# A change to a kernel

A Trainium2 kernel in raw Bass. Each change is traced through the code before it is run; then its result is given, and at the end why.

## The inputs

From the reference program:

~~~python
kernel_name = 'mk_seq_preln_d1_jaxref_r8_c625b3'
~~~

The reference program's inputs, by name, type and shape:

~~~text
L0_attn_x: float32 [4, 1024, 256]
L0_attn_Wqa: float32 [256, 64]
L0_attn_Wqb: float32 [64, 3072]
L0_attn_Wkva: float32 [256, 128]
L0_attn_Wkvb: float32 [64, 4096]
L0_attn_Wout: float32 [2048, 256]
L0_ffn_gate_w: float32 [64, 256]
L0_ffn_mask_up_w: float32 [8, 256, 8]
L0_ffn_gate_proj_w: float32 [8, 176, 256]
L0_ffn_up_proj_w: float32 [8, 176, 256]
L0_ffn_down_proj_w: float32 [8, 256, 176]
L0_ffn_inv_map: int32 [8, 8]
~~~

## The kernel

This version passes the check below. Parts that the changes do not touch are left out, as marked.

~~~python
import numpy as np
import concourse.bass as bass
from concourse import mybir
from contextlib import ExitStack
F32 = mybir.dt.float32
F32R = mybir.dt.float32r
BF16 = mybir.dt.bfloat16
I32 = mybir.dt.int32
ALU = mybir.AluOpType
ACT = mybir.ActivationFunctionType
AX = mybir.AxisListType
B, N, D = 4, 1024, 256
# ... lines 13 to 15 left out
P = 128
KC = D // P
NT = N // P
PAIRS = H // 2
# ... lines 20 to 22 left out
G, GS, I, E, TOPK = 8, 8, 176, 64, 8
# ... lines 24 to 26 left out
GB = 2 * P
QC = 512
NC2 = N // QC
PW = [[(4 * c + j + 1) * P for j in range(4)] for c in range(NC2)]
POFF = [[sum(PW[c][:j]) for j in range(4)] for c in range(NC2)]
# ... lines 32 to 43 left out
    def next(self):
        self.n += 1
        return self.tensor[:, self.n:self.n + 1]
# ... lines 47 to 65 stand in the diff
        vareps, rstd = sb("vareps", [P, 2, NT]), sb("rstd", [P, 2, NT])
        nmean, shift, minus_half = sb("minus_mean", [P, 2, NT]), sb("shift", [P, 2, NT]), sb("p_minus_half", [P, 4])
        spot_v = Spots(sb("spot_v", [1, 64]))
        ps = ctx.enter_context(nc.psum_tensor("wps", [P, 8, 512], F32))
# ... lines 70 to 72 left out
        kq_stored, wq_stored = [sem("even_keys_stored"), sem("odd_keys_stored")], sem("wq_stored")
        bn_done, epsilon, root = sem("statistics_of_tile"), sem("epsilon_added"), sem("root_done")
        DONE = {kind: sem("p_" + kind) for kind in
                ("stats_done", "scale_ready", "x_normal", "xT_ps", "xT_high", "xT_low", "in_high", "in_low", "proj_ps",
# ... lines 77 to 83 stand in the diff
        def RS(b, g):
            return ("scale_ready", b, g)
        def NM(b, g):
            return ("x_normal", b, g)
        def TX(b, k, g):
            return ("xT_ps", b, k, g)
        def XH(b, k, g):
            return ("xT_high", b, k, g)
        def XL(b, k, g):
            return ("xT_low", b, k, g)
        def PJ(b, c, w):
            return ("proj_ps", b, c, w)
        def QH_(b, c):
            return ("xq_high", b, c)
        def QL(b, c):
            return ("xq_low", b, c)
        def R1(b, c):
            return ("k_rotated", b, c)
        def R2(b, c):
            return ("k_turned", b, c)
        def KA(b, c):
            return ("k_added", b, c)
        def KH(b, c):
            return ("k_high", b, c)
        def KL(b, c):
            return ("k_low", b, c)
        def TV(b):
            return ("values_ps", b)
        def VO(b):
            return ("values_done", b)
        def PR(i):
            return ("prod_ps", i)
        def PH(i):
            return ("prod_high", i)
        def PL(i):
            return ("prod_low", i)
        def RH():
            return ("rope_high",)
        def RL():
            return ("rope_low",)
        def INH():
            return ("in_high",)
        def INL():
            return ("in_low",)
        def TH():
            return ("turned_high",)
        def TL():
            return ("turned_low",)
        def QM(a):
            return ("proj_ps", 0, 0, "m", a)
        def QT():
            return ("proj_ps", 0, 0, "t")
        def U1(a):
            return ("u_rotated", a)
        def U2(a):
            return ("u_turned", a)
# ... lines 140 to 143 left out
        def UL(a):
            return ("u_low", a)
        BATCHES = [2, 3, 0, 1]
        HEADS = list(range(4, H)) + [0, 1, 2, 3]
        TENSOR = [TX(2, 0, 0), TX(2, 0, 1), TX(2, 1, 1), TX(2, 1, 0), PJ(2, 1, "q"), PJ(2, 1, "k"), TX(3, 0, 0), PJ(2,
# ... lines 149 to 154 left out
        VECTOR = [ST(2, 0), ST(2, 1), ST(3, 0), XL(2, 0, 0), ST(3, 1), INL(), XL(2, 0, 1), XL(2, 1, 1), XL(2, 1, 0),
                  QL(2, 1), R2(2, 1), XL(3, 0, 0), XL(3, 1, 0), R1(2, 0), R1(2, 1), R2(2, 0), XL(3, 1, 1), QL(2, 0),
                  XL(3, 0, 1), R2(3, 0), QL(3, 0), ST(0, 0), RL(), R1(3, 0), R2(3, 1), QL(3, 1), ST(0, 1), PL(0),
                  XL(0, 0, 0), XL(0, 1, 0), PL(12), PL(2), PL(4), R1(3, 1), TL(), ST(1, 0), XL(0, 0, 1), XL(0, 1, 1),
                  PL(6), PL(11), ST(1, 1), PL(7), R1(0, 0), PL(13), R2(0, 0), QL(0, 0), QL(0, 1), R2(0, 1), XL(1, 1,
                  0), R1(0, 1), XL(1, 0, 0), U1(0), U2(0), PL(3), PL(1), XL(1, 0, 1), U2(1), U1(1), XL(1, 1, 1), R2(1,
                  0), QL(1, 0), R1(1, 0), PL(5), PL(9), PL(8), R1(1, 1), R2(1, 1), PL(10), PL(14), QL(1, 1), PL(15)]
        SCALAR = [INH(), NM(2, 0), XH(2, 0, 0), NM(2, 1), XH(2, 0, 1), XH(2, 1, 1), NM(3, 0), XH(2, 1, 0), QH_(2, 1),
                  NM(3, 1), XH(3, 0, 0), XH(3, 1, 0), XH(3, 0, 1), XH(3, 1, 1), QH_(2, 0), QH_(3, 0), KH(2, 0), KH(2,
                  1), RH(), VO(2), TH(), QH_(3, 1), NM(0, 0), PH(0), PH(2), KH(3, 0), XH(0, 0, 0), XH(0, 1, 0),
                  PH(12), PH(4), NM(0, 1), XH(0, 1, 1), XH(0, 0, 1), PH(11), PH(6), PH(7), QH_(0, 0), NM(1, 0), QH_(0,
                  1), PH(13), VO(3), XH(1, 1, 0), KH(3, 1), NM(1, 1), XH(1, 0, 0), PH(1), XH(1, 0, 1), PH(3), KH(0,
                  0), KH(0, 1), XH(1, 1, 1), PH(8), PH(5), UH(0), QH_(1, 0), VO(0), PH(9), UH(1), QH_(1, 1), PH(10),
                  PH(14), KH(1, 0), PH(15), KH(1, 1), VO(1)]
        POOL = [RS(2, 0), RS(2, 1), RS(3, 0), RS(3, 1), KA(2, 0), KA(2, 1), KL(2, 0), RS(0, 0), KA(3, 0), RS(0, 1),
                KL(2, 1), KL(3, 0), RS(1, 0), KA(3, 1), RS(1, 1), KL(3, 1), KA(0, 0), KA(0, 1), UA(0), KL(0, 0), KL(0,
                1), UA(1), UL(0), KA(1, 0), UL(1), KA(1, 1), KL(1, 0), KL(1, 1)]
        COUNT = {}
        for order in (TENSOR, VECTOR, SCALAR, POOL):
            for x in order:
                COUNT[x] = 1 + sum(1 for y in COUNT if y[0] == x[0])
        def done(x):
            return DONE[x[0]], COUNT[x]
        def turn(b):
            return BATCHES.index(b)
        def before(b, n=1):
            return BATCHES[turn(b) - n] if turn(b) >= n else None
        SHARE_T = [x for x in TENSOR if x[0] in ("xT_ps", "values_ps")]
        SHARE_PJ = [x for x in TENSOR if x[0] == "proj_ps"]
        SHARE_PR = [x for x in TENSOR if x[0] == "prod_ps"]
        def bank(x):
            if x in SHARE_T:
                return 2 + SHARE_T.index(x) % 2
# ... lines 188 to 202 stand in the diff
            return w[:, :, part, a * P:a * P + ROPE]
        def turned(part, h):
# ... lines 205 to 207 left out
        def early_low(eng, x):
# ... lines 209 to 213 left out
            return eng.tensor_tensor(t.ql[:, a, 0:QC], u_rot1[:, a, :], t.qh[:, a, 0:QC].bitcast(F32), ALU.subtract)
        WQ_PARTS = [(t.wqs, slice(0, 2)), (wq, slice(2, PAIRS))]
        @block.sync
        def _(sp):
# ... lines 218 to 224 left out
            def load_in():
                sp.dma_start(raw_in[:], ins["W_in"]).then_inc(in_loaded, 16)
            def load_tables():
                sp.dma_start(t.cosT[:], ins["cos"]).then_inc(tables_loaded, 16)
                sp.dma_start(t.sinT[:], ins["sin"]).then_inc(tables_loaded, 16)
            def load_rope():
                sp.dma_start(raw_pe[:], ins["Wqb_rope"]).then_inc(rope_loaded, 16)
            def load_heads(n):
                sp.dma_start(heads[:, 4 * n:4 * n + 4, :], ins["heads"][:, 4 * n:4 * n + 4, :]).then_inc(heads_loaded[n], 16)
            def load_out(n):
                h = HEADS[4 * n]
                sp.dma_start(wout[:, h:h + 4, :], ins["Wout"].rearrange("(h p) n -> p h n", p=P)[:, h:h + 4, :])\
                    .then_inc(heads_loaded[n], 16)
            def store_keys(b):
                for x in [f(b, c) for c in range(NC2) for f in (KL, QL)] + [VO(b)]:
                    sp.wait_ge(*done(x))
                for n, keys in enumerate((t.kTh, t.kTl, t.xq)):
                    sp.dma_start(t.kq_dram[b - 2, :, n, :], keys[:, b % 2, :].bitcast(F32)).then_inc(kq_stored[b % 2], 16)
                sp.dma_start(t.v_dram[b].rearrange("(t p) d -> p t d", p=P), t.v32[:, b % 2]).then_inc(kq_stored[b % 2], 16)
            def store_values(b):
                sp.wait_ge(*done(VO(b)))
                sp.dma_start(t.v_dram[b].rearrange("(t p) d -> p t d", p=P), t.v32[:, b % 2]).then_inc(t.values_stored, 16)
            def store_wq(pair):
                for h in (2 * pair, 2 * pair + 1):
                    sp.wait_ge(*done(PL(HEADS.index(h))))
                sp.dma_start(t.wq_dram[pair], wq[:, pair - 2].bitcast(F32)).then_inc(wq_stored, 16)
            load_x(2, (0,))
            sp.dma_start(t.ident[:], ins["ident"]).then_inc(ident_loaded, 16)
# ... lines 253 to 267 left out
            sp.dma_start(t.mask[:, N - P:N], ins["mask"]).then_inc(t.mask_loaded, 16)
            for b in (2, 3):
                store_keys(b)
# ... lines 271 to 277 stand in the diff
        def _(pe):
            def transpose_x(x):
                _, b, k, g = x
# ... lines 281 to 285 left out
            def queries(x):
                pe.wait_ge(*done(QL(0, 0)))
# ... lines 288 to 290 left out
                else:
                    a = x[4]
                    pe.wait_ge(*done(RL()))
                    pe.wait_ge(*done(PL(HEADS.index(a))))
                    weights = [t.wqs[:, 0, wp, a * P:(a + 1) * P] for wp in range(2)]
                for wp in range(2):
                    last = mm(nc, ps[:, bank(x), :], weights[wp], t.xq[:, 0, 0:QC], wp == 0, wp == 1)
                return last
            def project(x):
# ... lines 300 to 302 left out
                for k in (0, 1):
                    pe.wait_ge(*done(XL(b, k, c)))
                pe.wait_ge(*done(INL()))
                s, which = turn(b) % 2, 0 if w == "q" else 1
                for k in range(KC):
                    for n, (wp, xp) in enumerate(((0, xTh), (0, xTl), (1, xTh))):
                        last = mm(nc, ps[:, bank(x), :], w_in[:, wp, which, k, :], xp[:, s, k, c * QC:(c + 1) * QC],
                                  k == 0 and n == 0, k == KC - 1 and n == 2)
                return last
            def transpose_values(x):
                _, b = x
                for c in range(NC2):
                    pe.wait_ge(*done(R1(b, c)))
                for i in range(NT):
                    last = nc.tensor.transpose(ps[:, bank(x), i * RANK:(i + 1) * RANK],
                                               rot1[64:128, i // 4, (i % 4) * P:(i % 4 + 1) * P],
# ... lines 319 to 326 left out
            job = {"xT_ps": transpose_x, "proj_ps": project, "values_ps": transpose_values, "prod_ps": products}
            pe.wait_ge(ident_loaded, 16)
            for x in TENSOR:
# ... lines 330 to 332 left out
        @block.scalar
        def _(act):
            def in_high(x):
# ... lines 336 to 344 left out
            def input_high(x):
# ... lines 346 to 350 left out
                return nc.scalar.copy(xTh[:, turn(b) % 2, k, g * QC:(g + 1) * QC], ps[:, bank(TX(b, k, g)), :])
            def saved(b):
                if b < 2:
                    act.wait_ge(kq_stored[b % 2], 64)
            def query_input(x):
# ... lines 356 to 358 left out
                return nc.scalar.copy(t.xq[0:64, b % 2, c * QC:(c + 1) * QC], ps[0:64, bank(PJ(b, c, "q")), :])
# ... lines 360 to 369 left out
            def products_high(x):
                i = x[1]
                h, at = HEADS[i], bank(PR(i))
# ... lines 373 to 376 left out
            def rope_high(x):
# ... lines 378 to 382 left out
            def turned_high(x):
# ... lines 384 to 400 left out
        def _(dve):
# ... lines 402 to 424 left out
            def key_rotated(x):
# ... lines 426 to 428 left out
                if turn(b) >= 1:
                    dve.wait_ge(*done(TV(before(b))))
                    dve.wait_ge(*done(KL(before(b), c)))
# ... lines 432 to 441 left out
            def products_low(x):
                i = x[1]
                h, at = HEADS[i], bank(PR(i))
# ... lines 445 to 450 left out
            def rope_low(x):
# ... lines 452 to 482 left out
        def _(pool):
            def scale(x):
                _, b, g = x
                n, at = COUNT[x], (slice(None), b % 2, slice(4 * g, 4 * g + 4))
                pool.wait_ge(*done(ST(b, g)))
                nc.gpsimd.tensor_scalar(vareps[at], aggr[at][:, :, 1], EPS, None, ALU.add).then_inc(epsilon, 1)
                nc.gpsimd.tensor_scalar(nmean[at], aggr[at][:, :, 0], -1.0, None, ALU.mult)
                pool.wait_ge(epsilon, n)
                nc.gpsimd.tensor_tensor(rstd[at], vareps[at], minus_half[:], ALU.pow).then_inc(root, 1)
                pool.wait_ge(root, n)
                return nc.gpsimd.tensor_tensor(shift[at], nmean[at], rstd[at], ALU.mult)
            def key_sum(x):
                _, b, c = x
                pool.wait_ge(*done(R1(b, c)))
                pool.wait_ge(*done(R2(b, c)))
# ... lines 498 to 504 left out
            def early_sum(x):
                a = x[1]
                pool.wait_ge(*done(U1(a)))
                pool.wait_ge(*done(U2(a)))
# ... lines 509 to 527 left out
def router_state(t, ins, sb, sem):
# ... lines 529 to 550 left out
    t.xn_ready, t.xT_ps, t.xT_h, t.xT_l = sem("f_xn_ready"), sem("f_xT_ps"), sem("f_xT_h"), sem("f_xT_l")
# ... lines 552 to 562 left out
def early_experts(nc, t):
    with ExitStack() as ctx:
        def sb(name, shape, dt=F32):
            return ctx.enter_context(nc.sbuf_tensor(name, shape, dt))
# ... lines 567 to 578 left out
def load_experts(nc, t, ins, q, pieces):
    for (a, b), raw in list(zip(PIECES[q], t.raw[q]))[pieces]:
        nc.sync.dma_start(raw, ins["gate_up"][:, q * WORDS[0] + a:q * WORDS[0] + b]).then_inc(t.gu_loaded[q], 16)
# ... lines 582 to 591 left out
    for m, at in [(10, GB)] + [(5, GB + 96)] if q else [(4, GB)]:
# ... lines 593 to 602 left out
        for g, m, first, width, at in mask_windows(q):
# ... lines 604 to 617 left out
def mask_spread(nc, t, q):
# ... lines 619 to 621 left out
    for m in (5, 6, 7, 8, 9, 10) if q else range(5):
        for g, rows, _ in MEMBERS[m]:
            row = slice(32 * (g % 4), 32 * (g % 4) + 32)
            if m in MIXED:
                at = GB + 96 if m == 5 else GB
# ... lines 627 to 645 left out
def first_quad_low(nc, t, n):
    (a, b), raw = PIECES[0][n], t.raw[0][n]
    nc.vector.wait_ge(t.first_high, FIRST_QUAD.index(n) + 1)
    nc.vector.tensor_tensor(t.wtl[0][:, a:b], raw, t.wth[0][:, a:b].bitcast(F32), ALU.subtract).then_inc(t.first_low, 1)
def load_router(nc, t, ins):
    nc.sync.dma_start(t.x2[0][:], t.x2_dram.rearrange("b (t p) d -> b p t d", p=P)[0][:, 0:HT, :])\
        .then_inc(t.x2_loaded[0], 16)
    nc.sync.dma_start(t.gw_raw[:], ins["gate_w"]).then_inc(t.r_loaded, 16)
    nc.sync.dma_start(t.hl_sign[:], ins["hl_sign"]).then_inc(t.r_loaded, 16)
    nc.sync.dma_start(t.eid[:], ins["eid"]).then_inc(t.r_loaded, 16)
    nc.sync.dma_start(t.inv_raw[:], ins["inv_map"].partition_broadcast(P)).then_inc(t.r_loaded, 16)
# ... lines 657 to 662 left out
def router_tensor(nc, t, H, part, bank):
    pe = nc.tensor
    if part in (0, 1):
# ... lines 666 to 674 left out
        last.then_inc(t.xT_ps, 1)
# ... lines 676 to 707 left out
def router_scalar(nc, t, H, part, bank):
    act = nc.scalar
    if part in (0, 1):
        act.wait_ge(t.xT_ps, 2 * H + part + 1)
# ... lines 712 to 813 left out
    pool.tensor_tensor(t.rstd[:], t.vareps[:], t.minus_half[:], ALU.pow).then_inc(t.rs, 1)
def router_norm(nc, t, H, i):
    nc.gpsimd.wait_ge(t.rs, H + 1)
# ... lines 817 to 828 stand in the diff
        pT[1] = sb("pT_second", [P, 2, BLOCKS[1], 4 * S32])
        acc = sb("acc", [P, 2, NT, D])
        o32 = sb("o32", [P, NC2, QC])
        oh, ol = sb("oh", [P, N], F32R), sb("ol", [P, N], F32R)
        rot2 = sb("rot2", [64, 2, QC])
# ... lines 834 to 836 left out
        linv_b = sb("linv_b", [P, 2, QC])
        banks = ctx.enter_context(nc.psum_tensor("aps", [P, 8, 512], F32))
# ... lines 839 to 850 left out
        l_cleared = sem("inverses_cleared")
        l_kept = [sem("inverses_0_kept"), sem("inverses_1_kept")]
        l_sb = [sem("inverses_0_in_sbuf"), sem("inverses_1_in_sbuf")]
# ... lines 854 to 860 stand in the diff
            return ("q", c, a)
        def S(c, a, j):
            return ("s", c, a, j)
# ... lines 864 to 897 left out
        TENSOR = [Q(1, 1), Q(1, 0), S(0, 0, 3), S(0, 1, 1), S(0, 0, 0), PV(1, 0), PV(1, 1), S(0, 1, 3), S(0, 0, 2),
# ... lines 899 to 901 left out
        VECTOR = [MAX(0, 1, 1), MAX(0, 0, 0), MAX(0, 0, 3), MAX(0, 0, 2), MAX(0, 0, 1), TURN(0, 0, 3), MAX(0, 1, 3),
# ... lines 903 to 907 left out
        SCALAR = [RAW(1, 1), RAW(1, 0), EXP(0, 1, 1), EXP(0, 0, 0), EXP(0, 0, 3), EXP(0, 0, 1), EXP(0, 0, 2),
# ... lines 909 to 911 left out
        POOL = [ROT(1, 1), ROT(1, 0), LOW(1, 1), LOW(1, 0), ROT(0, 0), ROT(0, 1), OLOW(1), LOW(0, 1), LOW(0, 0),
# ... lines 913 to 937 left out
        AFTER_EXPERTS = [x for x in VECTOR if x[0] == "max" and x[1] == 1][2]
        def R(part):
            return ("router", part)
        LAST = B * PAIRS
# ... lines 942 to 966 left out
        BODIES = range(LAST + 1)
# ... lines 968 to 982 left out
        COUNT, KINDS = {}, {}
# ... lines 984 to 995 left out
        def last_of(kind, c, pair):
# ... lines 997 to 1006 left out
        def banks_of(x, r):
            if x[0] == "p":
                return range(OB, OB + 4)
            return range(bank_of(x, r), bank_of(x, r) + (2 if x[0] == "s" and x[1] == 1 else 1))
        def takes_banks(x):
            return x[0] in ("s", "q", "y", "router", "mask") or x[0] == "p" and x[2] == 0
        USERS = {bank: [(x, r) for r in BODIES for x in tensor_body(r) if takes_banks(x) and bank in banks_of(x, r)]
# ... lines 1014 to 1024 left out
        def rotate(eng, x, r):
# ... lines 1026 to 1029 left out
            eng.tensor_tensor(rot2[:, k, :], rot2[:, k, :], t.sinT[:, cols], ALU.mult).then_inc(q_turned, 1)
            eng.tensor_tensor(rot1[0:64, k, :], rot1[0:64, k, :], t.cosT[0:64, cols], ALU.mult).then_inc(q_turned, 1)
            eng.wait_ge(q_turned, 2 * n)
            eng.tensor_tensor(rot1[0:64, k, :], rot1[0:64, k, :], rot2[:, k, :], ALU.add).then_inc(q_add, 1)
        def query_low(eng, x, r):
# ... lines 1035 to 1037 left out
            eng.tensor_tensor(ql[:, a, cols], rot1[:, rot_slot(x, r), :], qh[:, a, cols].bitcast(F32),
# ... lines 1039 to 1042 left out
        @block.sync
        def _(sp):
# ... lines 1045 to 1057 left out
            def swap(x, r):
                k = rot_slot(x, r)
                sp.wait_ge(q_raw, count(of("raw", x), r))
                sp.dma_start(rot2[0:32, k, :], rot1[32:64, k, :]).then_inc(q_swapped[k], 16)
                sp.dma_start(rot2[32:64, k, :], rot1[0:32, k, :]).then_inc(q_swapped[k], 16)
            def load_wq(pair):
                sp.dma_start(t.wqs[:, pair % 2].bitcast(F32), t.wq_dram[pair % PAIRS]).then_inc(wq_loaded[pair % 2], 16)
            def queries_of_second_half(pair):
                sp.wait_ge(q_ps, max(at_pair(Q(1, a), pair) for a in range(2)))
            def scores_of(pair):
                sp.wait_ge(s_ready, max(last_of("s", c, pair) for c in range(NC2)))
            def load_keys(b, n, half):
                keys, cols = (t.kTh, t.kTl, t.xq)[n], slice(half * QC, (half + 1) * QC)
# ... lines 1071 to 1081 left out
            def all_added(pair):
                for c in range(NC2):
                    sp.wait_ge(y_added, last_of("acc", c, pair))
            def after_job(r, n):
                b, k = divmod(r, PAIRS)
# ... lines 1087 to 1105 left out
                if 1 <= b and r < LAST and n in (5, 6) and k in (1, 2):
                    if n == 5:
                        all_added(PAIRS * b - 1)
# ... lines 1109 to 1112 left out
                if r == LAST - PAIRS:
                    if n == 1:
                        sp.wait_ge(x2_stored, 64)
                        load_router(nc, t, ins)
                    if n == 4:
                        load_experts(nc, t, ins, 0, slice(0, 1))
# ... lines 1119 to 1130 stand in the diff
                if r in (PAIRS + 1, 2 * PAIRS + 1):
                    sp.wait_ge(pv_done, last_of("p", 1, r - 2))
                for n, x in enumerate(sync_body(r)):
                    job[x[0]](x, r)
                    after_job(r, n)
                if r == LAST - 1:
                    queries_of_second_half(LAST - 2)
                    load_experts(nc, t, ins, 0, slice(2, 3))
                    sp.wait_ge(pv_done, last_of("p", 0, LAST - 1))
                    sp.dma_start(t.x2[1][:], x2_v[0][:, HT:2 * HT, :]).then_inc(t.x2_loaded[1], 16)
                    sp.dma_start(t.mu4[:], ins["mask_up_w"]).then_inc(t.mu_loaded, 16)
            scores_of(LAST - 1)
            queries_of_second_half(LAST - 1)
            load_experts(nc, t, ins, 1, slice(0, 4))
            sp.wait_ge(t.first_low, len(PIECES[0]))
            sp.dma_start(t.raw_d, ins["down"].rearrange("(m p) d -> p m d", p=P)).then_inc(t.down_loaded, 16)
            keep_mass(nc, t, 0)
            all_added(LAST - 1)
            for n in range(4):
                store_acc(B - 1, n)
        @block.tensor
# ... lines 1152 to 1157 stand in the diff
                        elif y[0] == "q":
                            pe.wait_ge(q_raw, count(of("raw", y), rr))
                        elif y[0] == "p":
                            pe.wait_ge(o_sb, count(O(y[1]), rr))
                        elif y[0] == "y":
# ... lines 1163 to 1168 stand in the diff
                    _, c, a = x
                    pair = r + age(x)
# ... lines 1171 to 1176 stand in the diff
                        last = mm(nc, banks[:, bank_of(x, r), :], t.wqs[:, pair % 2, wp, a * P:(a + 1) * P], rhs, wp == 0, wp == 1)
                    last.then_inc(q_ps, 1)
                def s_job(x):
# ... lines 1180 to 1186 stand in the diff
                    at = at_of(x, r)
                    tok = slice((4 * c + j) * P, (4 * c + j + 1) * P)
                    ends = sorted({0, min(QC - off, w), w})
                    segs = list(zip(ends, ends[1:]))
                    for k, (q, ks) in enumerate(((qh, (kTh, kTl)), (ql, (kTh,)))):
                        for s, e in segs:
                            for kk, kt in enumerate(ks):
                                last = mm(nc, sps[:, at + s:at + e], q[:, a, tok], kt[:, s:e],
                                          k == 0 and kk == 0, k == 1)
                    last.then_inc(s_ready, 1)
                def pv_job(x):
                    _, c, part = x
                    pair = r + age(x)
                    if part == 0:
                        if pair % PAIRS == 0:
                            b = pair // PAIRS
                            pe.wait_ge(values_loaded[b % 2], 64 * (b // 2 + 1))
                        pe.wait_ge(p_turned, last_of("tr", c, pair))
                        banks_free(x)
                    n = BLOCKS[c] // PARTS[c]
                    for b in range(part * n, (part + 1) * n):
                        for a in range(4):
# ... lines 1209 to 1213 left out
                            for h in range(2):
                                last = mm(nc, banks[64 * h:64 * h + 64, OB + a, s:4 * S32],
                                          vrep[32 * a:32 * a + 32, pair // PAIRS % 2, b, :],
                                          pT[c][32 * a:32 * a + 32, h, b, s:], b == 0, b == BLOCKS[c] - 1)
                    last.then_inc(pv_done, 1)
                def y_job(x):
# ... lines 1220 to 1223 left out
                    for k in range(2):
                        tok = slice((4 * c + 2 * i + k) * P, (4 * c + 2 * i + k + 1) * P)
                        out = banks[:, bank_of(x, r), k * D:(k + 1) * D]
                        for n, (o, w) in enumerate(((oh, t.w2h), (oh, t.w2l), (ol, t.w2h))):
                            last = mm(nc, out, o[:, tok], w[:, pair % PAIRS, :], n == 0, n == 2)
# ... lines 1229 to 1243 left out
        @block.scalar
        def _(act):
            def run(r):
                def raw_job(x):
# ... lines 1248 to 1253 left out
                    nc.scalar.copy(rot1[:, rot_slot(x, r), :], banks[:, bank_of(Q(c, a), r), :]).then_inc(q_raw, 1)
                def high_job(x):
# ... lines 1256 to 1260 left out
                    nc.scalar.copy(qh[:, a, c * QC:(c + 1) * QC], rot1[:, rot_slot(x, r), :]).then_inc(q_high, 1)
                def exp_job(x):
                    _, c, a, j = x
                    w, at = PW[c][j], at_of(S(c, a, j), r)
# ... lines 1265 to 1270 left out
                    nc.scalar.activation(probs[:, SLOT[x, r], 0:w], sps[:, at:at + w], ACT.Exp,
                                         bias=nmax[:, c, a, j:j + 1], scale=-1.0,
                                         accum_out=lsum[:, c, a, j:j + 1]).then_inc(e_done, 1)
                def ohigh_job(x):
# ... lines 1275 to 1279 left out
                    nc.scalar.copy(oh[:, c * QC:(c + 1) * QC], o32[:, c, :]).then_inc(o_high, 1)
# ... lines 1281 to 1284 left out
                def quad_job(x):
                    act.wait_ge(p_turned, last_of("tr", 1, LAST - 1))
                    act.wait_ge(pv_done, last_of("p", 0, LAST - 1))
# ... lines 1288 to 1290 left out
                for x in scalar_body(r):
                    job[x[0]](x)
                if r == LAST:
# ... lines 1294 to 1299 stand in the diff
        @block.vector
        def _(dve):
            def run(r):
                def max_job(x):
                    _, c, a, j = x
                    at = at_of(S(c, a, j), r)
# ... lines 1306 to 1309 left out
                    s = sps[:, at:at + PW[c][j]]
# ... lines 1311 to 1313 left out
                def turn_job(x):
                    _, c, a, j = x
                    w = PW[c][j]
# ... lines 1317 to 1322 stand in the diff
                def inv_job(x):
                    _, c = x
                    pair = r + age(x)
                    dve.wait_ge(e_done, last_of("exp", c, pair))
# ... lines 1327 to 1332 left out
                def o_job(x):
                    _, c = x
                    pair = r + age(x)
                    dve.wait_ge(pv_done, last_of("p", c, pair))
# ... lines 1337 to 1342 left out
                def acc_job(x):
                    _, c, i = x
                    pair = r + age(x)
                    b = pair // PAIRS
                    to = acc[:, 1 - b % 2, 4 * c + 2 * i:4 * c + 2 * i + 2, :].rearrange("p t d -> p (t d)")
                    if pair % PAIRS == 0:
# ... lines 1349 to 1356 left out
                def router_job(x):
                    part = x[1]
                    if part == 1:
                        dve.wait_ge(s_ready, max(last_of("s", c, LAST - 1) for c in range(NC2)))
                        dve.wait_ge(m_ready, max(last_of("max", c, LAST - 1) for c in range(NC2)))
# ... lines 1362 to 1381 left out
        @block.gpsimd
        def _(pool):
            def run(r):
# ... lines 1385 to 1388 left out
                def olow_job(x):
                    _, c = x
                    cols = slice(c * QC, (c + 1) * QC)
# ... lines 1392 to 1402 left out
                for x in pool_body(r):
                    job[x[0]](x)
                    if r == LAST - 1 and x == [y for y in pool_body(r) if y[0:2] == ("low", 1)][-1]:
                        pool.wait_ge(q_ps, max(at_pair(Q(1, a), LAST - PAIRS - 1) for a in range(2)))
# ... lines 1407 to 1412 left out
def ffn(nc, t, ins, out):
    HALVES = 2 * B
    TOTAL, LAG, SLOTS = HALVES * MC, 2, 3
    with ExitStack() as ctx:
        def sb(name, shape, dt=F32):
            return ctx.enter_context(nc.sbuf_tensor(name, shape, dt))
        def sem(name):
            return ctx.enter_context(nc.semaphore(name))
# ... lines 1421 to 1440 left out
        block = ctx.enter_context(nc.Block())
# ... lines 1442 to 1599 left out
        def _(dve):
            def second_quad_low():
                for n in (0, 2):
                    (a, b), raw = PIECES[1][n], t.raw[1][n]
                    dve.wait_ge(gu_h, SECOND_QUAD.index(n) + 1)
# ... lines 1605 to 1652 left out
        @block.gpsimd
        def _(pool):
            def second_quad_low():
                for n in (1, 3):
                    (a, b), raw = PIECES[1][n], t.raw[1][n]
                    pool.wait_ge(gu_h, SECOND_QUAD.index(n) + 1)
# ... lines 1659 to 1672 left out
            for n in range(TOTAL):
# ... lines 1674 to 1678 left out
                if m in (9, 10) and H + 2 < HALVES:
                    if m == 9:
                        router_root(nc, t, H + 2)
                        pool.wait_ge(t.xT_ps, 2 * H + 4)
# ... lines 1683 to 1686 left out
def build(nc, ins, out):
    with ExitStack() as ctx:
        t = Shared()
        t.wq_dram = nc.dram_tensor("wq_scratch", [PAIRS, P, 2, WQ], F32, kind="Internal").ap()
        t.kq_dram = nc.dram_tensor("keys_scratch", [2, P, 3, N], F32, kind="Internal").ap()
        t.v_dram = nc.dram_tensor("values_scratch", [B, N, RANK], F32, kind="Internal").ap()
        t.l_dram = nc.dram_tensor("inverses_scratch", [2, 8, P], F32, kind="Internal").ap()
        t.mass_dram = nc.dram_tensor("mass_scratch", [2, G, HN], F32, kind="Internal").ap()
        t.x2_dram = nc.dram_tensor("x2_scratch", [B, N, D], F32, kind="Internal").ap()
        t.ident = ctx.enter_context(nc.sbuf_tensor("ident", [P, P], F32))
        def shared(name, shape, dt=F32):
            return ctx.enter_context(nc.sbuf_tensor(name, shape, dt))
        def sem(name):
            return ctx.enter_context(nc.semaphore(name))
        with nc.sbuf_tensor("raw_numbers", [P, 10 * N], F32) as raw:
# ... lines 1702 to 1706 left out
        t.qh, t.ql = shared("qh", [P, 2, N], F32R), shared("ql", [P, 2, N], F32R)
        t.kTh, t.kTl = shared("kTh", [P, 2, N], F32R), shared("kTl", [P, 2, N], F32R)
        t.xq, t.v32 = shared("xq", [P, 2, N], F32R), shared("v32", [P, 2, NT, RANK])
# ... lines 1710 to 1716 stand in the diff
                t.raw_third = raw[:]
            with nc.sbuf_tensor("raw_down", [P, MC, D], F32) as raw:
                t.raw_d = raw[:]
            t.wqs = sb("wqs", [P, 2, 2, WQ], F32R)
# ... lines 1721 to 1728 stand in the diff
    theta = (10000.0 ** (-2.0 * j / ROPE)).astype(np.float32)
    ang = (np.arange(N, dtype=np.float32)[:, None] * theta[None, :]).astype(np.float64)
# ... lines 1731 to 1740 left out
def kernel(L0_attn_x, L0_attn_Wqa, L0_attn_Wqb, L0_attn_Wkva, L0_attn_Wkvb, L0_attn_Wout, L0_ffn_gate_w,
# ... lines 1742 to 1757 left out
    rope = wqb[:, :, NOPE:].reshape(RANK, PAIRS, 2, ROPE // 2, 2).transpose(0, 1, 2, 4, 3).reshape(RANK, PAIRS, 2, ROPE)
# ... lines 1759 to 1770 left out
    ins, feed = {}, {}
    for k, v in arrays.items():
        ins[k] = nc.dram_tensor(f"in_{k}", v.shape, mybir.dt.from_np(v.dtype), kind="ExternalInput").ap()
        feed[f"in_{k}"] = v
    out = nc.dram_tensor("out", (B, N, D), F32, kind="ExternalOutput").ap()
    build(nc, ins, out)
    r = run_bass_kernel_spmd(nc, [feed], core_ids=[0])
    return r.results[0]["out"]
~~~

## The check

Each version is built for the chip and then run in the instruction-level simulator with its race detector on. The run must end, and the outputs must be finite and agree with the reference within bounds. A version can fail by a data race, a semaphore race, a deadlock, NaN or inf, wrong values, a read of memory that it has not written, or a refusal by the build. The simulator fills memory that was never written with NaN and refuses most reads of bytes that still belong to an earlier tile.

## Change 1, to the kernel above

~~~diff
--- before.py
+++ after.py
@@ -47,19 +47,19 @@
 def vector_waits(nc, spots, semaphore, value):
     nc.vector.wait_ge(semaphore, value)
     nc.vector.memset(spots.next(), 0.0)
-def attention_prepare(nc, t, ins):
+def attention_prepare(nc, t, ins, block):
     with ExitStack() as ctx:
         def sb(name, shape, dt=F32):
             return ctx.enter_context(nc.sbuf_tensor(name, shape, dt))
         def sem(name):
-            return ctx.enter_context(nc.semaphore(name))
+            return t.sem(name)
         heads, wout = sb("heads", [P, H, 5 * RANK]), sb("wout", [P, H, D])
         raw_in, raw_pe = sb("raw_in", [P, 2, KC, P]), sb("raw_pe", [P, PAIRS, 2, ROPE])
         wq = sb("wq_others", [P, PAIRS - 2, 2, WQ], F32R)
+        rot1, rot2 = sb("p_rot1", [P, NC2, QC]), sb("p_rot2", [64, NC2, QC])
         w_in = sb("w_in", [P, 2, 2, KC, P], F32R)
         xb = [x.rearrange("p (t d) -> p t d", d=D) for x in t.early_x]
         xTh, xTl = sb("xTh", [P, 2, KC, N], F32R), sb("xTl", [P, 2, KC, N], F32R)
-        rot1, rot2 = t.rot1, sb("p_rot2", [64, NC2, QC])
         u_rot1, u_rot2 = sb("u_rot1", [P, 2, QC]), sb("u_rot2", [64, 2, QC])
         wqt = sb("wq_turned", [P, 2, 2, ROPE], F32R)
         stats, aggr = sb("stats", [P, B, NT, 6]), sb("aggr", [P, 2, NT, 2])
@@ -77,7 +77,6 @@
                  "xq_high", "xq_low", "k_rotated", "k_turned", "k_added", "k_high", "k_low", "values_ps", "values_done",
                  "prod_ps", "prod_high", "prod_low", "rope_high", "rope_low", "turned_high", "turned_low",
                  "u_rotated", "u_turned", "u_added", "u_high", "u_low")}
-        block = ctx.enter_context(nc.Block())
         x_v = ins["x"].rearrange("b (t p) d -> b p t d", p=P)
         def ST(b, g):
             return ("stats_done", b, g)
@@ -188,15 +187,21 @@
             if x in SHARE_PJ:
                 return 4 + SHARE_PJ.index(x) % 3
             return (1, 7, 0)[SHARE_PR.index(x) % 3]
+        def readers(y):
+            return {"xT_ps": lambda: [XL(*y[1:])], "values_ps": lambda: [VO(y[1])],
+                    "proj_ps": lambda: {"k": [R1(*y[1:3])], "q": [QL(*y[1:3]), R2(*y[1:3])],
+                                        "m": [U1(y[-1])], "t": [U2(0), U2(1)]}[y[3]],
+                    "prod_ps": lambda: [PL(y[1])]}[y[0]]()
         def user_before(x):
             for share, n in ((SHARE_T, 2), (SHARE_PJ, 3), (SHARE_PR, 3)):
                 if x in share and share.index(x) >= n:
-                    y = share[share.index(x) - n]
-                    return {"xT_ps": lambda: [XL(*y[1:])], "values_ps": lambda: [VO(y[1])],
-                            "proj_ps": lambda: {"k": [R1(*y[1:3])], "q": [QL(*y[1:3]), R2(*y[1:3])],
-                                                "m": [U1(y[-1])], "t": [U2(0), U2(1)]}[y[3]],
-                            "prod_ps": lambda: [PL(y[1])]}[y[0]]()
+                    return readers(share[share.index(x) - n])
             return []
+        t.wq_stored, t.kq_stored = wq_stored, kq_stored
+        t.bank_free = {bank(x): [done(y) for y in readers(x)] for x in TENSOR}
+        t.keys_made = [[done(f(b, c)) for f in (KL, QL) for c in range(NC2)] for b in range(2)]
+        t.first_queries = [done(UL(a)) for a in range(2)]
+        t.last_of = {x[0]: done(x) for order in (TENSOR, VECTOR, SCALAR, POOL) for x in order}
         def wq_of(h):
             return t.wqs[:, h // 2] if h < 4 else wq[:, h // 2 - 2]
         def rope_of(w, a, part):
@@ -271,7 +276,6 @@
             sp.wait_ge(*done(RL()))
             for pair in range(2, PAIRS):
                 store_wq(pair)
-            sp.wait_ge(wq_stored, 16 * (PAIRS - 2))
             for b in (0, 1):
                 store_values(b)
         @block.tensor
@@ -817,12 +821,12 @@
     to = t.xn_others if H else t.xn_first
     nc.gpsimd.tensor_scalar(to[:, i, :], t.x2[H % 3][:, i, :], t.aggr[:, i, 0:1], t.rstd[:, i:i + 1], ALU.subtract,
                             ALU.mult).then_inc(t.xn_ready, 1)
-def attention(nc, t, ins):
+def attention(nc, t, ins, block):
     with ExitStack() as ctx:
         def sb(name, shape, dt=F32):
             return ctx.enter_context(nc.sbuf_tensor(name, shape, dt))
         def sem(name):
-            return ctx.enter_context(nc.semaphore(name))
+            return t.sem(name)
         qh, ql, rot1, mask = t.qh, t.ql, t.rot1, t.mask
         pT = [sb("pT_first", [P, 2, BLOCKS[0], 4 * S32]), None]
         probs = sb("probs", [P, RING, N])
@@ -854,7 +858,6 @@
         pv_done = sem("pv_done")
         o_sb, o_high, o_low = sem("o_in_sbuf"), sem("o_high"), sem("o_low")
         y_ps, y_added = sem("y_ps"), sem("y_added")
-        block = ctx.enter_context(nc.Block())
         x_v = ins["x"].rearrange("b (t p) d -> b p t d", p=P)
         x2_v = t.x2_dram.rearrange("b (t p) d -> b p t d", p=P)
         def Q(c, a):
@@ -1119,12 +1122,19 @@
                 if r == LAST - PAIRS + 1 and n == 3:
                     load_experts(nc, t, ins, 0, slice(1, 2))
             job = {"spw": keep_inverses, "spr": spread_inverses, "sw": swap}
+            for kind in ("proj_ps", "u_low", "x_normal", "scale_ready", "prod_low", "rope_low"):
+                sp.wait_ge(*t.last_of[kind])
             for r in BODIES:
                 if 1 <= r and r + 1 < LAST:
                     queries_of_second_half(r - 1)
                     if r <= 2:
                         sp.wait_ge(wq_kept[r - 1], 16)
+                    if r == 1:
+                        sp.wait_ge(t.wq_stored, 16 * (PAIRS - 2))
                     load_wq(r + 1)
+                if r == PAIRS:
+                    for stored in t.kq_stored:
+                        sp.wait_ge(stored, 64)
                 if r in (PAIRS, 2 * PAIRS, 3 * PAIRS):
                     scores_of(r - 1)
                     queries_of_second_half(r - 1)
@@ -1152,6 +1162,10 @@
         def _(pe):
             def run(r):
                 def banks_free(x):
+                    for bank in banks_of(x, r):
+                        if USERS[bank][0] == (x, r):
+                            for reader in t.bank_free[bank]:
+                                pe.wait_ge(*reader)
                     for y, rr in bank_users(x, r):
                         if y[0] == "s":
                             pe.wait_ge(e_done, count(of("exp", y), rr))
@@ -1163,6 +1177,9 @@
                             pe.wait_ge(y_added, count(of("acc", y), rr))
                 def keys_here(pair):
                     b = pair // PAIRS
+                    if pair in (0, PAIRS):
+                        for made in t.keys_made[b]:
+                            pe.wait_ge(*made)
                     if b >= 2 and pair % PAIRS == 0:
                         pe.wait_ge(keys_loaded[b % 2], 96)
                 def q_job(x):
@@ -1171,6 +1188,8 @@
                     keys_here(pair)
                     if pair >= 2:
                         pe.wait_ge(wq_loaded[pair % 2], 16 * (pair // 2))
+                    else:
+                        pe.wait_ge(*t.last_of["prod_low"])
                     banks_free(x)
                     rhs = t.xq[:, pair // PAIRS % 2, c * QC:(c + 1) * QC]
                     for wp in range(2):
@@ -1180,7 +1199,9 @@
                     _, c, a, j = x
                     kTh, kTl = t.kTh[:, r // PAIRS % 2, :], t.kTl[:, r // PAIRS % 2, :]
                     keys_here(r)
-                    if c > 0 or r > 0:
+                    if c == 0 and r == 0:
+                        pe.wait_ge(*t.first_queries[a])
+                    else:
                         pe.wait_ge(q_split, at_pair(LOW(c, a), r))
                     banks_free(x)
                     w, off = PW[c][j], place(c, j)
@@ -1294,6 +1315,7 @@
                     nc.scalar.activation(t.spot_s[:, 1:2], t.spot_s[:, 0:1], ACT.Silu)
                 if r == LAST - 2:
                     router_weights_high(nc, t)
+            act.wait_ge(*t.last_of["prod_ps"])
             RAWS = [(x, r) for r in BODIES for x in scalar_body(r) if x[0] == "raw"]
             for r in BODIES:
                 run(r)
@@ -1317,6 +1339,10 @@
                     dve.wait_ge(e_done, count(EXP(c, a, j), r))
                     if r > 0:
                         dve.wait_ge(pv_done, last_of("p", c, r - 1))
+                    if r == 0 and c == 1:
+                        dve.wait_ge(t.wq_stored, 16 * (PAIRS - 2))
+                        for kind in ("proj_ps", "rope_high", "turned_high", "in_high", "k_low", "k_high"):
+                            dve.wait_ge(*t.last_of[kind])
                     nc.vector.transpose(pT[c][:, a, 0:w // S32, j * S32:(j + 1) * S32],
                                         probs[:, SLOT[EXP(c, a, j), r], 0:w].rearrange("p (b k) -> p b k", k=S32))\
                         .then_inc(p_turned, 1)
@@ -1710,7 +1736,8 @@
         t.cosT, t.mask, t.rot1 = shared("cosT", [P, N]), shared("mask_row", [P, N]), shared("rot1", [P, 2, QC])
         router_state(t, ins, shared, sem)
         t.values_stored, t.mask_loaded, t.mask_cleared = sem("values_stored"), sem("mask_loaded"), sem("mask_cleared")
-        with ExitStack() as at:
+        with ExitStack() as sems, ExitStack() as at:
+            t.sem = lambda name: sems.enter_context(nc.semaphore(name))
             def sb(name, shape, dt=F32):
                 return at.enter_context(nc.sbuf_tensor(name, shape, dt))
             with nc.sbuf_tensor("raw_third", [P, 2 * WQ], F32) as raw:
@@ -1721,8 +1748,9 @@
             t.sinT = sb("sinT", [64, N])
             t.w2h, t.w2l = sb("w2h", [P, PAIRS, D], F32R), sb("w2l", [P, PAIRS, D], F32R)
             early_experts(nc, t)
-            attention_prepare(nc, t, ins)
-            attention(nc, t, ins)
+            block = at.enter_context(nc.Block())
+            attention_prepare(nc, t, ins, block)
+            attention(nc, t, ins, block)
         ffn(nc, t, ins, out)
 def constants():
     j = np.arange(ROPE // 2)
~~~

### Trace

1. The hunks in order.
 - `attention_prepare` takes `block`, and its semaphores come from `t.sem`. `rot1` becomes a local `p_rot1` [P, 2, 512], allocated after `wq_others` and before `w_in`, and `p_rot2` moves with it.
 - The local Block is dropped.
 - `readers` is factored out, and `t.wq_stored`, `t.kq_stored`, `t.bank_free`, `t.keys_made`, `t.first_queries` and `t.last_of` are set.
 - Sync's `wait_ge(wq_stored, 16 * (PAIRS - 2))` goes.
 - `attention` takes `block` and `t.sem`.
 - Sync gets six waits at its start, then the `wq_stored` and `kq_stored` waits.
 - Tensor gets bank, key, weight and `first_queries` waits.
 - Scalar waits on the last `prod_ps`.
 - Vector waits at `r == 0 and c == 1` in `turn_job`.
 - `build` opens one Block inside `at`, shared by both phases.

2. What the removed block boundary did. Earlier, the first Block's end separated the phases on all engines. Now each engine runs prepare, then attention, in its own stream, while SBUF of prepare (`heads`, `wout`, `raw_in`, `raw_pe`, `wq`, `w_in`, `xTh`, ...) is freed at `with ExitStack() as ctx` exit and handed to attention's `pT_first`, `probs`, `pT_second`, `acc`, `o32`, `oh`, `ol`, `rot2` and others. Semaphores outlive both functions through `sems`. `with ExitStack() as sems, ExitStack() as at` closes `at`, hence the Block, first. That nesting is sound.

3. Does a second `@block.sync` in one Block work? Each decorator receives the engine and appends code; both phases register five functions on one Block. No printed line forbids it.

4. Semaphore count. Prepare has about 29 kinds in `DONE` plus some eighteen more; attention has perhaps 30 to 40; shared and router semaphores some 44. The sum fits in the 256 on the core, of which some are reserved.

5. SBUF. `p_rot1` adds 2*512*4 = 4096 bytes per partition in the prepare phase only. The prepare sum, from printed buffers with PAIRS = 8, H = 16: the RANK and WQ lines are left out. RANK is 64 by `rot1[64:128]`, ROPE 64, WQ 256 by `a * P`. `heads` 16*320*4 = 20480; `wout` 16384; `raw_in` 2048; `raw_pe` 4096; `wq` 6*2*256*4 = 12288; `rot1` 4096; `rot2` 4096; `w_in` 4096; xTh and xTl 16384 each; u_rot 8192; wqt 1024; small ones about 1 KiB. That is about 110 KiB. The shared part: ident 512; qh, ql, kTh, kTl, xq 8192 each = 40960; v32 4096; cosT, mask, rot1 12288; wqs 4096; sinT 4096; w2h, w2l 16384; router and expert buffers are left out. The total cannot be formed.

6. Overlap layout. Prepare offsets from a base: heads 0–20480, wout 20480–36864, raw_in 36864–38912, raw_pe 38912–43008, wq 43008–55296, rot1 55296–59392, rot2 59392–63488, w_in 63488–67584, xTh 67584–83968, xTl 83968–100352, u_rot1 100352–104448, u_rot2 –108544, wqt –109568, then stats. Attention: pT_first 0 of 2*BLOCKS[0]*128*4; BLOCKS[0] is 512/32 = 16 so 16384 bytes; probs RING*4096; pT_second 2*32*512 = 32768; acc 2*8*256*4 = 16384; o32 4096; oh, ol 8192; rot2 4096. RING is left out.

7. First writers in attention. Exponentials at r = 0 write `probs` at 16384 upward: over heads' tail, wout, raw_in, raw_pe, wq, depending on RING. Scalar waits `t.last_of["prod_ps"]` first: all products done by TensorE, hence `heads` and `wout` reads done if the products read those. But who else reads that range? `raw_in` is read by INH (ScalarE) and INL (VectorE); `raw_pe` by RH, RL, TH and TL; wq by QM/QT no (wqs), by PL and RL, by sync's `store_wq`, and written by PH, PL, RH and RL. Suppose RING = 6: probs is 16384–40960, reaching raw_pe by 2 KiB; RING = 5 ends at 36864, exactly at raw_in. Are RL and INL ordered before EXP? EXP waits on `m_ready` from MAX presumably, and MAX is issued on VectorE after all its prepare work; the engine is FIFO and the MAX semaphore follows. In-order queue ends earlier reads, and the skill says ACT/DVE are strict FIFO. The race detector might need more, but PL(15) and the products chain cover: PE waits `rope_low` in QM, and the last product follows. INL is waited by `project`. So closed by TensorE's own waits, carried through `prod_ps`.

8. `pT_first` at 0–16384 over `heads`: written by VectorE's TURN jobs with c = 0, after `e_done`, which ScalarE raises after its `prod_ps` wait. Closed transitively.

9. `pT_second` after probs: with RING 6, 40960–73728, over raw_pe, wq, rot1, rot2, w_in and xTh's start. The vector waits at `c == 1` name `wq_stored` (store_wq reads wq), `proj_ps` (w_in and xTh reads), `rope_high`, `turned_high`, `in_high`, `k_low`, `k_high` (rot1 readers Pool and Scalar). `values_ps` reads rot1 by TensorE; proj_ps last versus TV order: is TV(1) after the last proj_ps? Transposes read `rot1[64:128]`; VO(1) is last in SCALAR, after KH(1,1). The turn at c == 1 follows exp on ScalarE, which follows VO(1) in queue and its prod_ps wait; VO(1) waits on TV(1) by count, since it reads that bank. `swaps` of k (rot2) read rot1 by DMA: R2 is said `k_turned` on VectorE from `xq_low` psum, not a DMA. `k_added` writes rot1 and precedes k_low. Closed.

10. `acc`, `o32`, `oh`, `ol`, `rot2` lie at 73728–~131 KiB, over xTh, xTl, u_rot and beyond. Writers: sync's swaps into `rot2` wait `proj_ps`, `u_low`, `x_normal`, `scale_ready`, `prod_low`, `rope_low`. Acc's first writer is sync's DMA load, ordered behind those opening waits; VectorE adds into it after PV and Y. Early x buffers `t.early_x` share `raw_numbers` space, aliasing unseen; x_normal covers NM and XT transposes go with proj_ps. Pool's ROT writes rot1 after `q_raw`.

11. Shared `t.rot1`: formerly prepare's own; now attention's RAW writes `t.rot1` with no prepare user. It is read only after RAW. Is `t.rot1` used by router in the left-out lines? Unchanged.

12. PSUM. `wps` and `aps` both occupy eight banks. `bank_free = {bank(x): [...] for x in TENSOR}` keeps the last user per bank: banks 2,3; 4–6; 1,7,0. All eight are present. `banks_free` waits for the first user per bank. For "p" jobs with part 0, it runs `banks_free`; others do too. `USERS[bank][0] == (x, r)` compares with the same x and r. "y" calls sit in left-out lines. The last user reader is the low reader: for T, XL follows XH by subtraction; PL follows PH; k: R1 only. The bank of PJ "k" is read by R1 alone. "q" by QL and R2. VO alone.

13. Weights and queries. Pairs 0 and 1 read `t.wqs` from h < 4 plus rope columns; `prod_low` last is PL(15), VectorE FIFO after RL. S(0,a,.) at r = 0 waits UL(a); `qh` by UH precedes UL. `keys_made[b]` waits KL and QL of both c. xq rows from R2? `queries` in prepare reads after QL(0,0). Closed. But the DRAM reload of batch 2 and 3 keys waits `kq_stored`, 64 each: four DMAs of 16 each. Matches.

14. Values. `t.v_dram` for b 0, 1 is stored on sync; `values_loaded` uses `t.values_stored` in unseen lines. v32 loads into vrep must have waited `values_stored` before. For b = 2, 3, v_dram writes raise `kq_stored`; loads come after r = PAIRS. Are they loaded earlier? Values for b = 2 load only after earlier pairs' use.

15. wq load at r = 1 is pair 2, behind `wq_stored` 96. Pairs 0 and 1 are kept by `wq_kept` from wqs after `prod_low`. x reload into acc or x2: in unseen after_job, ordered after sync's opening waits.

16. Deadlock. Sync's opening waits need prepare items only; sync's own prepare stores depend on prepare engines only. Vector's `wq_stored` needs sync stores, which precede. No cycle.

17. Forecast. The riskiest new access is VectorE's `pT_second` write over prepare's `wq`, `rot1` and `w_in`; the `turn_job` waits, plus `proj_ps` and `prod_ps`, close it. The waits match reader lists closely, and no printed line leaves a hole; a race in an omitted memset or load is the residual risk.

Verdict before the run: it passes the check (chance of passing: 69 in 100).

### Result

The version passed the check.

## Why change 1 passed

A near version failed with a data race:

~~~text
PsumBankConflict: PSUM bank conflict (core 0): PE WRITE(aps) and the earlier Activation READ(wps) both use PSUM bank 6, partitions 0-31, and nothing orders them: the earlier instruction is Activation instruction #100 and engine PE is only synchronized with Activation instructions through #98.
Prior Instruction I-699 : ACT TensorCopy wait:S[odd_keys_stored]>=64 out=[dt.float32r@xq_set+1536:[[2048, 64], [1, 512]]] in=[dt.float32@wps_set+3072:[[4096, 64], [1, 512]]]  update:S[p_xq_high]++1
[cut]
~~~

From that version to this one (the hunks that bear on the fault; 11 others are left out):

~~~diff
--- before.py
+++ after.py
@@ -188,13 +188,19 @@
                 return 4 + SHARE_PJ.index(x) % 3
             return (1, 7, 0)[SHARE_PR.index(x) % 3]
+        def readers(y):
+            return {"xT_ps": lambda: [XL(*y[1:])], "values_ps": lambda: [VO(y[1])],
+                    "proj_ps": lambda: {"k": [R1(*y[1:3])], "q": [QL(*y[1:3]), R2(*y[1:3])],
+                                        "m": [U1(y[-1])], "t": [U2(0), U2(1)]}[y[3]],
+                    "prod_ps": lambda: [PL(y[1])]}[y[0]]()
         def user_before(x):
             for share, n in ((SHARE_T, 2), (SHARE_PJ, 3), (SHARE_PR, 3)):
                 if x in share and share.index(x) >= n:
-                    y = share[share.index(x) - n]
-                    return {"xT_ps": lambda: [XL(*y[1:])], "values_ps": lambda: [VO(y[1])],
-                            "proj_ps": lambda: {"k": [R1(*y[1:3])], "q": [QL(*y[1:3]), R2(*y[1:3])],
-                                                "m": [U1(y[-1])], "t": [U2(0), U2(1)]}[y[3]],
-                            "prod_ps": lambda: [PL(y[1])]}[y[0]]()
+                    return readers(share[share.index(x) - n])
             return []
+        t.wq_stored, t.kq_stored = wq_stored, kq_stored
+        t.bank_free = {bank(x): [done(y) for y in readers(x)] for x in TENSOR}
+        t.keys_made = [[done(f(b, c)) for f in (KL, QL) for c in range(NC2)] for b in range(2)]
+        t.first_queries = [done(UL(a)) for a in range(2)]
+        t.last_of = {x[0]: done(x) for order in (TENSOR, VECTOR, SCALAR, POOL) for x in order}
         def wq_of(h):
             return t.wqs[:, h // 2] if h < 4 else wq[:, h // 2 - 2]
@@ -1151,4 +1163,8 @@
             def run(r):
                 def banks_free(x):
+                    for bank in banks_of(x, r):
+                        if USERS[bank][0] == (x, r):
+                            for reader in t.bank_free[bank]:
+                                pe.wait_ge(*reader)
                     for y, rr in bank_users(x, r):
                         if y[0] == "s":
~~~

The place that the message concerns is PSUM: `wps` and `aps` both cover all eight banks, and with one shared Block no block end separates the phases. `t.bank_free` keeps, for each bank, the readers of its last prepare user. In `banks_free`, `if USERS[bank][0] == (x, r)` makes the first attention user wait for them. SHARE_PJ rotates over banks 4 to 6.

The near version already shares the Block; it lacks `t.bank_free` and that loop. Its message shows PE writing bank 6 of `aps` after an Activation read of `wps`, I-699, with nothing ordering them. Offset 3072 is 6 * 512, so bank 6. The output `xq_set+1536`, the `odd_keys_stored` wait and the `p_xq_high` increment identify `query_input` for `QH_(1, 1)`.

For a "q" bank, `readers` lists QL and R2, not QH itself. QH is covered because QL subtracts the high part and so likely waits for it; that wait is left out.

The rule is the message's: a PSUM bank may not be written by one engine while another's read in the same 32-partition quadrant of that bank is unordered. The PSUM skill page agrees, calling such an overlap a hardware error. Other new waits guard SBUF reuse, keys and weights. One of them, the `prod_low` wait in `q_job`, may order this read too, because PL(15) stands after QL(1, 1) in VECTOR; the shown hunk that sets `t.last_of` is part of it, so the run does not show that the `bank_free` loop alone was needed.

The trace in hindsight. The verdict was right. Step 17 named an SBUF write as the riskiest access, while the near version's fault lay in PSUM; step 12 met that point by testing `bank_free` against the first user of each bank. Step 12's `"q" by QL and R2` is false as a reader list: the printed `query_input` copies from that bank too, and I-699 is that copy. Step 4's "about 29 kinds" is 30. Step 5's "about 110 KiB" is 109568 + 1424 = 110992 bytes, about 108.4 KiB, under its assumed WQ. Step 10's "~131 KiB" is 73728 + 32768 = 106496 bytes, 104 KiB, for the buffers it lists with RING 6.

Steps 7, 9 and 10 guess RING; steps 10, 12, 14 and 15 rest partly on left-out lines. The pass settles, for this check, the doubts over SBUF reuse, space, and deadlock.

To carry over. When two phases lose the block boundary between them, check for every PSUM bank that the second phase's first writer waits for all readers of the first phase's last user, including a reader covered only through another's wait.
